# A change to a kernel

A Trainium2 kernel in raw Bass. Each change is traced through the code before it is run; then its result is given, and at the end why.

## The inputs

From the reference program:

~~~python
kernel_name = 'mk_gnn_preln_d2_gnn_r8_4e2f96'
~~~

The reference program's inputs, by name, type and shape:

~~~text
x: float32 [12500, 64]
src: int32 [400000]
dst: int32 [400000]
edge_attr_32: float32 [400000, 32]
L0_gnn_W1n: float32 [64, 128]
L0_gnn_b1n: float32 [128]
L0_gnn_W2n: float32 [128, 64]
L0_gnn_b2n: float32 [64]
L0_gnn_W1e: float32 [32, 64]
L0_gnn_b1e: float32 [64]
L0_gnn_W2e: float32 [64, 64]
L0_gnn_b2e: float32 [64]
L0_gnn_res_w: float32 [1]
L0_gnn_dp_scale: float32 [1]
L0_gnn_gamma: float32 [64]
L0_gnn_beta: float32 [64]
L1_gnn_W1: float32 [128, 64]
L1_gnn_b1: float32 [64]
L1_gnn_W2: float32 [64, 64]
L1_gnn_b2: float32 [64]
~~~

## The kernel

This version passes the check below. Parts that the changes do not touch are left out, as marked.

~~~python
from contextlib import ExitStack
import concourse.bass as bass
from concourse import mybir
F32 = mybir.dt.float32
BF16 = mybir.dt.bfloat16
I32 = mybir.dt.int32
U32 = mybir.dt.uint32
ALU = mybir.AluOpType
ACT = mybir.ActivationFunctionType
AX_X = mybir.AxisListType.X
P = 128
SC = 512
J = SC // P
NP = 125
CH = 20
GB = 4
EPS = 1e-5
SLOPE = 0.1
ROUND = 12582912.0
BIG = 3.3895313892515355e38
FLT_MAX = 3.4028234663852886e38
def stream_sizes(n_edges):
    tiles = -(-n_edges // (2 * SC))
    return tiles, tiles * SC
def build(nc, x, src_streams, dst, attr_streams, W1n, b1n, W2n, b2n, W1e, b1e, W2e, b2e,
          res_w, dp_scale, gamma, beta, W1, b1, W2, b2, out):
    N, D = x.shape
    E = dst.shape[0]
    EA = W1e.shape[0]
    HN = W1n.shape[1]
    ST, SE = stream_sizes(E)
    SEAM = E - SE
    ROW1 = 1 - 2 * SEAM
    NC = N // NP
    NCH = NC // CH
    NG = NC // GB
    GPC = CH // GB
    HC = E // P
    HT = 2 * J
    H_LAST = HC - HT * (ST - 1)
    assert NC * NP == N and NC % CH == 0 and CH == 5 * GB and HC * P == E
    assert D == 64 and EA == 32 and HN == 128 and ST % 2 == 1 and ST >= 5 and 0 < H_LAST <= HT
    assert NC <= 128 and 2 * SE + N < 2 ** 24
    node_table = nc.dram_tensor("node_table", (N, D), F32, kind="Internal").ap()
    node_table1 = nc.dram_tensor("node_table1", (N, D), F32, kind="Internal").ap()
    scan_rows = nc.dram_tensor("scan_rows", (2 * SE, D), F32, kind="Internal").ap()
    scan_rows1 = nc.dram_tensor("scan_rows1", (2 * SE, D), F32, kind="Internal").ap()
    first_rows = nc.dram_tensor("first_rows", (2 * SE + N, D), F32, kind="Internal").ap()
    same_row = nc.dram_tensor("same_row", (E,), BF16, kind="Internal").ap()
    with ExitStack() as ctx:
        ctx.enter_context(nc.allow_non_contiguous_dma(reason="columns of constants"))
        def sb(name, shape, dt=F32):
            return ctx.enter_context(nc.sbuf_tensor(name, shape, dt))
        def sem(name):
            return ctx.enter_context(nc.semaphore(name))
        def sems(name, n=2):
            return [sem(f"{name}_{i}") for i in range(n)]
        psum = ctx.enter_context(nc.psum_tensor("psum", [P, 8, SC], F32))
        bank = [psum[:, i, :] for i in range(8)]
        x_sb = sb("x_sb", [NP, NC * D])
        h_sb = sb("h_sb", [NP, NC * D])
        agg_sb = sb("agg_sb", [NP, NC * D])
        first_sb = sb("first_sb", [P, NC * D])
        sq_sb = sb("sq_sb", [NP, CH * D])
        stat_sum = sb("stat_sum", [NP, CH])
        stat_sd = sb("stat_sd", [NP, CH])
        hT_sb = [sb(f"hT_sb{i}", [P, 2 * NP]) for i in range(2)]
        hid_n_sb = [sb(f"hid_n_sb{i}", [P, GB * NP]) for i in range(2)]
# ... lines 69 to 93 left out
        before = sb("before", [NP, NP])
# ... lines 95 to 127 left out
        act_sb = sb("act_sb", [P, SC])
        const_in, dst_in, idx_in = sem("const_in"), sem("dst_in"), sem("idx_in")
        x_in = sems("x_in", NCH)
        pool_ready, dve_ready, weights_ready = sem("pool_ready"), sem("dve_ready"), sem("weights_ready")
        pool_step, pool_const = sem("pool_step"), sem("pool_const")
        prep_step, same_stored = sem("prep_step"), sem("same_stored")
        n0_dve, n0_act = sem("n0_dve"), sem("n0_act")
        n0_tp, n0_hT, n0_mm1, n0_lin, n0_hid, n0_mm2, n0_xt = [sem("n0_" + s) for s in ("tp", "hT", "mm1", "lin", "hid", "mm2", "xt")]
        table_stored, table1_stored = sem("table_stored"), sem("table1_stored")
        idx_ready = sem("idx_ready")
        attr_in, seg_in, got_in, stored = sems("attr_in"), sems("seg_in"), sems("got_in"), sems("stored")
        zeroed = sem("zeroed")
        hid_lin = sem("hid_lin")
        hid_mm, hid_ready, e_mm, e_ready, mask_done = [sem(s) for s in ("hid_mm", "hid_ready", "e_mm", "e_ready", "mask_done")]
        xT_done, msg_done, run_done, back_done, rows_ready = [sem(s) for s in ("xT_done", "msg_done", "run_done", "back_done", "rows_ready")]
        hot_ready, hist_mm, hist_added = sem("hot_ready"), sem("hist_mm"), sem("hist_added")
        plan_step, before_mm, before_ready = sem("plan_step"), sem("before_mm"), sem("before_ready")
        seam_in, seam1_in = sem("seam_in"), sem("seam1_in")
        ext_in, ext1_in = sems("ext_in", NCH), sems("ext1_in", NCH)
        n1_dve, n1_act = sem("n1_dve"), sem("n1_act")
        n1_tp, n1_hT, n1_mm, n1_first, n1_src, n1_span = [sem("n1_" + s) for s in ("tp", "hT", "mm", "first", "src", "span")]
        scattered, held_row_ready, held_mm, held_init_ready = [sem(s) for s in ("scattered", "held_row_ready", "held_mm", "held_init_ready")]
        idx1_ready = sem("idx1_ready")
        seg1_in, held_rows_in, got1_in, stored1 = sems("seg1_in"), sems("held_rows_in"), sems("got1_in"), sems("stored1")
        m01_done, lim_done, aT_done, aT_ready, held_done = [sem(s) for s in ("m01_done", "lim_done", "aT_done", "aT_ready", "held_done")]
        bT_done, pre_done, act_done, m_mm, m_ready = [sem(s) for s in ("bT_done", "pre_done", "act_done", "m_mm", "m_ready")]
        run1_done, back1_done, rows1_ready = sem("run1_done"), sem("back1_done"), sem("rows1_ready")
        n2_dve, out_stored = sem("n2_dve"), sem("out_stored")
        K0D, K0A = 6, 3
        def since(count, first):
            return not isinstance(count, int) or count >= first
        def supertiles(eng, body):
            body(0, 0, 0)
            body(1, 0, 1)
            with eng.Fori(1, ST // 2) as i:
                body(i * 2, i, 0)
                body(i * 2 + 1, i, 1)
            body(ST - 1, ST // 2, 0, True)
        def blocks(t, c0, n=CH):
            return t[0:NP, c0 * D:(c0 + n) * D].rearrange("p (c d) -> p c d", d=D)
        def over_d(col, c0):
            return col[:, c0:c0 + CH].unsqueeze(2).broadcast_to((NP, CH, D))
        def over_c(row, n=CH):
            return row[:, :].unsqueeze(1).broadcast_to((NP, n, D))
        def edge_order(ps):
            return ps[:, :].rearrange("f (j p) -> f p j", j=J)
        def products(q):
            b = 2 + 2 * (q % 2)
            return psum[0:NP, b:b + 2, 0:4 * D].rearrange("p h (i w) -> p h i w", i=2)
        def by_half(t, q):
            return t[0:NP, q * GB * D:(q + 1) * GB * D].rearrange("p (i h d) -> p h i d", i=2, h=2)
        def node_view(table):
            return table.rearrange("(p c) d -> p (c d)", p=NP)
        def tile_rows(table, t):
            return table[bass.ds(t * (2 * SC), 2 * SC), :].rearrange("(p j) d -> p (j d)", p=P)
        block = ctx.enter_context(nc.Block())
        @block.sync
        def _(sp):
            for ch in range(NCH):
                cols = slice(ch * CH * D, (ch + 1) * CH * D)
                for a, b in ((0, 112), (112, NP)):
                    sp.dma_start(x_sb[a:b, cols], node_view(x)[a:b, cols]).then_inc(x_in[ch], 16)
            sp.wait_ge(dve_ready, 1)
            sp.dma_start(dst_sb, dst.rearrange("(p c) -> p c", p=P)).then_inc(dst_in, 16)
# ... lines 192 to 194 left out
            sp.dma_start(same_row.rearrange("(p c) -> p c", p=P), same_sb[:, :]).then_inc(same_stored, 16)
            for ch in range(NCH):
                sp.wait_ge(n0_xt, (ch + 1) * GPC)
                cols = slice(ch * CH * D, (ch + 1) * CH * D)
                for a, b in ((0, 112), (112, NP)):
                    sp.dma_start(node_view(node_table)[a:b, cols], agg_sb[a:b, cols]).then_inc(table_stored, 16)
            sp.wait_ge(same_stored, 16)
            sp.wait_ge(pool_const, 1)
            def load(t, u, k):
                if since(t, 2):
                    sp.wait_ge(hid_mm, t - 1)
                    sp.nop(nofuse=True)
                sp.dma_start(attr_sb[k][:, :], attr_streams[:, bass.ds(t * SC, SC)]).then_inc(attr_in[k], 16)
                if since(t, 2):
                    sp.wait_ge(mask_done, t - 1)
                    sp.nop(nofuse=True)
                for s in range(2):
                    sp.dma_start(seg_sb[k][s:s + 1, :], same_row[bass.ds(t * SC + s * SEAM, SC)].rearrange("(a n) -> a n", a=1)).then_inc(seg_in[k], 16)
            def store(t, u, k):
                sp.dma_start(tile_rows(first_rows, t), zeros[:, :]).then_inc(zeroed, 16)
                sp.wait_ge(rows_ready, t + 1)
                sp.nop(nofuse=True)
                sp.dma_start(tile_rows(scan_rows, t), rows_sb[k][:, :]).then_inc(stored[k], 16)
# ... lines 218 to 230 left out
            sp.dma_start(seam_row[:, :], scan_rows[2 * (SEAM - 1), :].partition_broadcast(NP)).then_inc(seam_in, 16)
            for ch in range(NCH):
                sp.wait_ge(n1_src, (ch + 1) * GPC)
                cols = slice(ch * CH * D, (ch + 1) * CH * D)
                for a, b in ((0, 112), (112, NP)):
                    sp.dma_start(node_view(node_table1)[a:b, cols], agg_sb[a:b, cols]).then_inc(table1_stored, 16)
            sp.wait_ge(scattered, NC * 16)
            def load1(t, u, k):
                if since(t, 2):
                    sp.wait_ge(lim_done, t - 1)
                    sp.nop(nofuse=True)
                for s in range(2):
                    sp.dma_start(seg_sb[k][s:s + 1, :], same_row[bass.ds(t * SC + s * SEAM, SC)].rearrange("(a n) -> a n", a=1)).then_inc(seg1_in[k], 16)
                if since(t, 2):
                    sp.wait_ge(aT_done, t - 1)
                    sp.nop(nofuse=True)
                sp.dma_start(held_in[k][:, :], tile_rows(first_rows, t)).then_inc(held_rows_in[k], 16)
            def store1(t, u, k):
                sp.wait_ge(rows1_ready, t + 1)
                sp.nop(nofuse=True)
                sp.dma_start(tile_rows(scan_rows1, t), rows_sb[k][:, :]).then_inc(stored1[k], 16)
# ... lines 252 to 264 left out
            sp.dma_start(seam_row1[:, :], scan_rows1[2 * (SEAM - 1), :].partition_broadcast(NP)).then_inc(seam1_in, 16)
            for ch in range(NCH):
                sp.wait_ge(n2_dve, (ch + 1) * K2D)
                cols = slice(ch * CH * D, (ch + 1) * CH * D)
                for a, b in ((0, 112), (112, NP)):
                    sp.dma_start(node_view(out)[a:b, cols], h_sb[a:b, cols]).then_inc(out_stored, 16)
            sp.wait_ge(out_stored, 32 * NCH)
        @block.gpsimd
        def _(pool):
            pool.memset(ident[:, :], 0.0).then_inc(pool_step, 1)
            pool.memset(before[:, :], 1.0).then_inc(pool_step, 1)
            pool.memset(sel01[:, :, :], 0.0).then_inc(pool_step, 1)
            pool.memset(sel_lim[:, :, :], 0.0).then_inc(pool_step, 1)
            pool.iota(iota_i[:, :], [[1, P]], base=0, channel_multiplier=0).then_inc(pool_step, 1)
            pool.iota(node_id_i[:, :], [[1, NC]], base=0, channel_multiplier=NC).then_inc(pool_step, 1)
            pool.wait_ge(pool_step, 4)
            pool.affine_select(out=ident[:, :], in_=ident[:, :], compare_op=ALU.not_equal, fill=1.0, base=0,
                               pattern=[[-1, P]], channel_multiplier=1).then_inc(pool_ready, 1)
            pool.affine_select(out=before[:, :], in_=before[:, :], compare_op=ALU.is_gt, fill=0.0, base=0,
                               pattern=[[1, NP]], channel_multiplier=-1).then_inc(pool_ready, 1)
            pool.affine_select(out=sel01[:, :, :], in_=sel01[:, :, :], compare_op=ALU.not_equal, fill=0.5, base=0,
                               pattern=[[-1, 2], [0, D]], channel_multiplier=1).then_inc(pool_step, 1)
            pool.wait_ge(pool_step, 7)
            pool.affine_select(out=sel01[:, :, :], in_=sel01[:, :, :], compare_op=ALU.not_equal, fill=0.5, base=-2,
                               pattern=[[0, 2], [0, D]], channel_multiplier=1).then_inc(pool_ready, 1)
            pool.affine_select(out=sel_lim[:, :, :], in_=sel_lim[:, :, :], compare_op=ALU.not_equal, fill=BIG, base=0,
                               pattern=[[-1, 2], [0, D]], channel_multiplier=1).then_inc(pool_ready, 1)
            pool.memset(zeros[:, :], 0.0).then_inc(pool_const, 1)
            pool.wait_ge(table_stored, 32 * NCH)
            def gather(table, ready, used, landed, t, k):
                pool.wait_ge(ready, t + 1)
                if since(t, 2):
                    pool.wait_ge(used, t - 1)
                pool.nop(nofuse=True)
                for j in range(J):
                    for s in range(2):
                        pool.indirect_dma_start(
                            got_sb[k][:, (2 * j + s) * D:(2 * j + s + 1) * D], None, table,
                            bass.IndirectOffsetOnAxis(ap=idx_sb[k][:, s * J + j:s * J + j + 1].bitcast(U32), axis=0)
                        ).then_inc(landed[k], 16)
            supertiles(pool, lambda t, u, k, last=False: gather(node_table, idx_ready, xT_done, got_in, t, k))
            pool.wait_ge(plan_step, LAST_IDX_STEP)
            pool.wait_ge(stored[0], 16 * (ST // 2 + 1))
            pool.wait_ge(stored[1], 16 * (ST // 2))
            pool.wait_ge(table_stored, 32 * NCH)
            for c in range(NC):
                pool.indirect_dma_start(agg_sb[:, c * D:(c + 1) * D], None, scan_rows,
                                        bass.IndirectOffsetOnAxis(ap=last_idx[:, c:c + 1].bitcast(U32), axis=0)
                                        ).then_inc(ext_in[c // CH], 16)
            pool.wait_ge(zeroed, 16 * ST)
            pool.wait_ge(plan_step, PLAN_STEPS)
            for c in range(NC):
                pool.wait_ge(n1_first, c // GB + 1)
                pool.indirect_dma_start(first_rows, bass.IndirectOffsetOnAxis(ap=first_idx[:, c:c + 1].bitcast(U32), axis=0),
                                        first_sb[0:NP, c * D:(c + 1) * D], None).then_inc(scattered, 16)
            pool.wait_ge(table1_stored, 32 * NCH)
            supertiles(pool, lambda t, u, k, last=False: gather(node_table1, idx1_ready, bT_done, got1_in, t, k))
            pool.wait_ge(stored1[0], 16 * (ST // 2 + 1))
            pool.wait_ge(stored1[1], 16 * (ST // 2))
            for c in range(NC):
                pool.indirect_dma_start(agg_sb[:, c * D:(c + 1) * D], None, scan_rows1,
                                        bass.IndirectOffsetOnAxis(ap=last_idx[:, c:c + 1].bitcast(U32), axis=0)
                                        ).then_inc(ext1_in[c // CH], 16)
        @block.scalar
        def _(act):
            def const(dst_ap, src_ap):
                act.dma_start(dst_ap, src_ap).then_inc(const_in, 16)
            def column(v):
                return v.rearrange("(n a) -> n a", a=1)
# ... lines 334 to 337 left out
            const(b2n_row[:, :], b2n.partition_broadcast(NP))
            act.wait_ge(dve_ready, 2)
            for s in range(2):
                const(W1e_sb[s * EA:(s + 1) * EA, s * D:(s + 1) * D], W1e)
                const(W2e_sb[s * D:(s + 1) * D, s * D:(s + 1) * D], W2e)
                const(b1e_sb[s * D:(s + 1) * D, :], column(b1e))
                const(b2e_sb[s * D:(s + 1) * D, :], column(b2e))
                const(W2_sb[s * D:(s + 1) * D, s * D:(s + 1) * D], W2)
                const(b2_sb[s * D:(s + 1) * D, :], column(b2))
                const(Wab_sb[s * D:(s + 1) * D, 0:D], W1[0:D, :])
            for s in range(2):
                const(Wab_sb[s * D:(s + 1) * D, D:2 * D], W1[D:2 * D, :])
            const(b1_row[:, :], b1.partition_broadcast(NP))
            const(gamma_row[:, :], gamma.partition_broadcast(NP))
            const(beta_row[:, :], beta.partition_broadcast(NP))
            const(scales[:, 0:1], res_w.partition_broadcast(NP))
            const(scales[:, 1:2], dp_scale.partition_broadcast(NP))
            def squares(ch, dve_sem, d0, act_sem):
                act.wait_ge(dve_sem, d0 + 3)
                act.activation(blocks(sq_sb, 0), blocks(h_sb, ch * CH), ACT.Square).then_inc(act_sem, 1)
            def deviation(dve_sem, d0, act_sem):
                act.wait_ge(dve_sem, d0 + 4)
                act.activation(stat_sd[:, :], stat_sum[:, :], ACT.Sqrt, bias=eps_sb[0:NP, :], scale=1.0 / D).then_inc(act_sem, 1)
            def relu_chunk(ch, dve_sem, d0, act_sem):
                act.wait_ge(dve_sem, d0 + 6)
                act.activation(blocks(h_sb, ch * CH), blocks(h_sb, ch * CH), ACT.Relu).then_inc(act_sem, 1)
            def hT_copy(q, tp, mm, hT):
                act.wait_ge(tp, q + 1)
                if q >= 2:
                    act.wait_ge(mm, q - 1)
                act.activation(hT_sb[q % 2][:, :], bank[q % 2][:, 0:2 * NP], ACT.Copy).then_inc(hT, 1)
            def n0_group(q):
                hT_copy(q, n0_tp, n0_mm1, n0_hT)
                act.wait_ge(n0_mm1, q + 1)
                if q >= 2:
                    act.wait_ge(n0_mm2, q - 1)
                b = 2 + 2 * (q % 2)
                act.activation(hid_n_sb[q % 2][:, :].rearrange("h (e n) -> h e n", e=2), psum[:, b:b + 2, 0:2 * NP],
                               ACT.Identity, bias=b1n_sb[:, :]).then_inc(n0_lin, 1)
            act.wait_ge(dve_ready, 3)
            act.wait_ge(const_in, 16 * N_CONSTS)
            for ch in range(NCH + 1):
                for g in range(GPC):
                    if ch:
                        n0_group((ch - 1) * GPC + g)
                    if ch < NCH and g == 0:
                        squares(ch, n0_dve, K0D * ch, n0_act)
                    if ch < NCH and g == 1:
                        deviation(n0_dve, K0D * ch, n0_act)
                    if ch < NCH and g == 2:
                        relu_chunk(ch, n0_dve, K0D * ch, n0_act)
            def rows_copy(t, u, k, back, store_sem, ready):
                act.wait_ge(back, t + 1)
                if since(u, 1):
                    act.wait_ge(store_sem[k], u * 16)
                act.activation(rows_sb[k][:, :], bank[6][:, :], ACT.Copy).then_inc(ready, 1)
            def edge_mlp(t):
                act.wait_ge(hid_mm, t + 1)
                if since(t, 1):
                    act.wait_ge(e_mm, t)
                act.activation(hid_sb[:, :], bank[0][:, :], ACT.Identity, bias=b1e_sb[:, :]).then_inc(hid_lin, 1)
                act.wait_ge(e_mm, t + 1)
                if since(t, 1):
                    act.wait_ge(msg_done, t)
                act.activation(eT_sb[:, :], bank[1][:, :], ACT.Identity, bias=b2e_sb[:, :]).then_inc(e_ready, 1)
            def layer0(t, u, k, last=False):
                if since(t, 1):
                    rows_copy(t - 1, u + k - 1, 1 - k, back_done, stored, rows_ready)
                if not last:
                    edge_mlp(t + 1)
            edge_mlp(0)
            supertiles(act, layer0)
            rows_copy(ST - 1, ST // 2, 0, back_done, stored, rows_ready)
            act.wait_ge(before_mm, 1)
            act.activation(before_sb[:, :], bank[7][0:NP, 0:1], ACT.Copy).then_inc(before_ready, 1)
            def n1_source(q):
                act.wait_ge(n1_first, q + 1)
                act.activation(by_half(agg_sb, q), products(q)[:, :, :, D:2 * D], ACT.Copy).then_inc(n1_src, 1)
            for ch in range(NCH + 1):
                d0 = K1D * ch
                for g in range(GPC):
                    if ch:
                        q = (ch - 1) * GPC + g
                        hT_copy(q, n1_tp, n1_mm, n1_hT)
                        if q:
                            n1_source(q - 1)
                    if ch < NCH and g == 0:
                        squares(ch, n1_dve, d0 + N1_LN0, n1_act)
                    if ch < NCH and g == 1:
                        deviation(n1_dve, d0 + N1_LN0, n1_act)
                    if ch < NCH and g == 2:
                        squares(ch, n1_dve, d0 + N1_LN1, n1_act)
                    if ch < NCH and g == 3:
                        deviation(n1_dve, d0 + N1_LN1, n1_act)
                    if ch < NCH and g == 4:
                        relu_chunk(ch, n1_dve, d0 + N1_LN1, n1_act)
            n1_source(NG - 1)
            act.wait_ge(n1_span, 1)
            act.wait_ge(dve_ready, 4)
            act.activation(held_row[0:1, D:P], bank[7][0:1, 0:D], ACT.Copy).then_inc(held_row_ready, 1)
            act.wait_ge(held_mm, 1)
            act.activation(held_init[:, :], bank[5][:, 0:1], ACT.Copy).then_inc(held_init_ready, 1)
            def a_copy(t):
                act.wait_ge(aT_done, t + 1)
                if since(t, 1):
                    act.wait_ge(held_done, t)
                act.activation(aT_sb[:, :].rearrange("f (p j) -> f p j", j=J), edge_order(bank[4]), ACT.Copy).then_inc(aT_ready, 1)
            def layer1(t, u, k, last=False):
                act.wait_ge(pre_done, t + 1)
                if since(t, 1):
                    act.wait_ge(m_mm, t)
                act.activation(act_sb[:, :], pre_sb[:, :], ACT.Relu).then_inc(act_done, 1)
                if since(t, 1):
                    rows_copy(t - 1, u + k - 1, 1 - k, back1_done, stored1, rows1_ready)
                if not last:
                    a_copy(t + 1)
                act.wait_ge(m_mm, t + 1)
                if since(t, 1):
                    act.wait_ge(run1_done, t)
                act.activation(msg_sb[:, :], bank[5][:, :], ACT.Identity, bias=b2_sb[:, :]).then_inc(m_ready, 1)
            a_copy(0)
            supertiles(act, layer1)
            rows_copy(ST - 1, ST // 2, 0, back1_done, stored1, rows1_ready)
        @block.tensor
        def _(pe):
            pe.wait_ge(pool_ready, 4)
            pe.wait_ge(const_in, 16 * N_CONSTS)
            pe.wait_ge(weights_ready, 1)
            def transposes(q, h_ready, h_count, hT, tp):
                pe.wait_ge(h_ready, h_count)
                if q >= 2:
                    pe.wait_ge(hT, q - 1)
                for i in range(2):
                    c = q * GB + 2 * i
                    last = pe.transpose(bank[q % 2][:, i * NP:(i + 1) * NP], h_sb[:, c * D:(c + 2) * D], ident[0:NP, 0:NP])
                last.then_inc(tp, 1)
            def n0_first(q):
                pe.wait_ge(n0_hT, q + 1)
                if q >= 2:
                    pe.wait_ge(n0_lin, q - 1)
                for half in range(2):
                    last = pe.matmul(bank[2 + 2 * (q % 2) + half][:, 0:2 * NP], W1n_sb[half * D:(half + 1) * D, :],
                                     hT_sb[q % 2][half * D:(half + 1) * D, :], start=True, stop=True)
                last.then_inc(n0_mm1, 1)
            def n0_second(q):
                pe.wait_ge(n0_hid, q + 1)
                if q >= 2:
                    pe.wait_ge(n0_xt, q - 1)
                for c in range(GB):
                    at = (c % 2) * 2 * NP + (c // 2) * NP
                    last = pe.matmul(bank[6 + q % 2][0:NP, c * D:(c + 1) * D], hid_n_sb[q % 2][:, at:at + NP], W2n_sb[:, :],
                                     start=True, stop=True)
                last.then_inc(n0_mm2, 1)
            for q in range(NG + 2):
                if q < NG:
                    transposes(q, n0_act, K0A * (q // GPC + 1), n0_hT, n0_tp)
                if 0 < q <= NG:
                    n0_first(q - 1)
# ... lines 496 to 499 left out
            def mask(sel, b, k):
                return pe.matmul(bank[b][:, :], sel[:, :, :].rearrange("r s d -> r (s d)"), seg_sb[k][:, :], start=True, stop=True)
            def transpose_rows(b, rows):
                for j in range(J):
                    last = pe.transpose(bank[b][:, j * P:(j + 1) * P], rows(j), ident[:, :])
                return last
            def gathered(k):
                return lambda j: got_sb[k][:, j * P:(j + 1) * P]
            def scanned(k):
                return lambda j: run_sb[k][:, :].rearrange("f (p j) -> f p j", j=J)[:, :, j]
            def histogram(t, n):
                pe.wait_ge(hot_ready, t * 2 + 2)
                if since(t, 1):
                    pe.wait_ge(hist_added, t)
                for c in range(n):
                    last = pe.matmul(bank[5][0:NP, 0:NC], hot_hi[:, c, :], hot_lo[:, c, :], start=(c == 0), stop=(c == n - 1))
                last.then_inc(hist_mm, 1)
            def edge_mlp(t, u, k):
                pe.wait_ge(attr_in[k], u * 16 + 16)
                if since(t, 1):
                    pe.wait_ge(hid_lin, t)
                pe.matmul(bank[0][:, :], W1e_sb[:, :], attr_sb[k][:, :], start=True, stop=True).then_inc(hid_mm, 1)
                pe.wait_ge(hid_ready, t + 1)
                if since(t, 1):
                    pe.wait_ge(e_ready, t)
                pe.matmul(bank[1][:, :], W2e_sb[:, :], hid_sb[:, :], start=True, stop=True).then_inc(e_mm, 1)
            def back(t, k, run, rows, done):
                pe.wait_ge(run, t + 1)
                if since(t, 1):
                    pe.wait_ge(rows, t)
                transpose_rows(6, scanned(k)).then_inc(done, 1)
# ... lines 531 to 551 left out
            def n1_products(q):
                pe.wait_ge(n1_hT, q + 1)
                if q >= 2:
                    pe.wait_ge(n1_first, q - 1)
                if q >= 2:
                    pe.wait_ge(n1_src, q - 1)
                for c in range(GB):
                    half = c % 2
                    last = pe.matmul(bank[2 + 2 * (q % 2) + half][0:NP, (c // 2) * 2 * D:(c // 2 + 1) * 2 * D],
                                     hT_sb[q % 2][half * D:(half + 1) * D, (c // 2) * NP:(c // 2 + 1) * NP],
                                     Wab_sb[half * D:(half + 1) * D, :], start=True, stop=True)
                last.then_inc(n1_mm, 1)
            def n1_seam(q):
                pe.wait_ge(n1_first, q + 1)
                for c in range(q * GB, (q + 1) * GB):
                    last = pe.matmul(bank[7][0:1, 0:D], span_plan[:, c:c + 1], first_sb[0:NP, c * D:(c + 1) * D],
                                     start=(c == 0), stop=(c == NC - 1))
                return last
            pe.wait_ge(plan_step, PLAN_STEPS)
            for q in range(NG + 2):
                if 0 < q <= NG and q % GPC == 0:
                    n1_products(q - 1)
                if q < NG:
                    transposes(q, n1_act, K1A * (q // GPC + 1), n1_hT, n1_tp)
                if 0 < q <= NG and q % GPC != 0:
                    n1_products(q - 1)
                if q > 1:
                    last = n1_seam(q - 2)
            last.then_inc(n1_span, 1)
            pe.wait_ge(held_row_ready, 1)
            pe.wait_ge(dve_ready, 4)
            pe.matmul(bank[5][:, 0:1], held_row[:, :], one_sb[:, :], start=True, stop=True).then_inc(held_mm, 1)
            pe.wait_ge(held_init_ready, 1)
            pe.wait_ge(n1_first, NG)
            pe.wait_ge(n1_src, NG)
            def held_part(t, u, k):
                pe.wait_ge(seg1_in[k], u * 32 + 32)
                if since(t, 1):
                    pe.wait_ge(held_done, t)
                mask(sel01, 0, k).then_inc(m01_done, 1)
                pe.wait_ge(held_rows_in[k], u * 16 + 16)
                if since(t, 1):
                    pe.wait_ge(aT_ready, t)
                transpose_rows(4, lambda j: held_in[k][:, j * P:(j + 1) * P]).then_inc(aT_done, 1)
            def layer1(t, u, k, last=False):
                pe.wait_ge(got1_in[k], u * (HT * 16) + HT * 16)
# ... lines 598 to 615 left out
        def _(dve):
            V = nc.vector
# ... lines 618 to 621 left out
            V.memset(W2_sb[:, :], 0.0).then_inc(dve_ready, 1)
            V.memset(eps_sb[:, :], EPS).then_inc(dve_ready, 1)
            V.memset(ones_plan, 1.0)
            V.memset(one_sb[:, :], 1.0)
            V.memset(held_row[:, :], 0.0)
            V.memset(counts[:, :], 0.0)
            for k in range(2):
                last = V.memset(seg_sb[k][:, :], 1.0)
            last.then_inc(dve_ready, 1)
            def norm_chunk(ch, src_blocks, dve_sem, act_sem, kd, d0, ka, a0, beside):
                hc = blocks(h_sb, ch * CH)
                D0, A0 = kd * ch + d0, ka * ch + a0
                V.tensor_reduce(stat_sum[:, :], src_blocks, AX_X, ALU.add).then_inc(dve_sem, 1)
                dve.wait_ge(dve_sem, D0 + 1)
                V.tensor_scalar(stat_sum[:, :], stat_sum[:, :], 1.0 / D, None, ALU.mult).then_inc(dve_sem, 1)
                dve.wait_ge(dve_sem, D0 + 2)
                V.tensor_tensor(hc, src_blocks, over_d(stat_sum, 0), ALU.subtract).then_inc(dve_sem, 1)
                beside()
                dve.wait_ge(act_sem, A0 + 1)
                V.tensor_reduce(stat_sum[:, :], blocks(sq_sb, 0), AX_X, ALU.add).then_inc(dve_sem, 1)
                dve.wait_ge(act_sem, A0 + 2)
                V.reciprocal(stat_sd[:, :], stat_sd[:, :]).then_inc(dve_sem, 1)
                dve.wait_ge(dve_sem, D0 + 5)
                V.tensor_tensor(hc, hc, over_d(stat_sd, 0), ALU.mult).then_inc(dve_sem, 1)
            def leaky(t, ready):
                V.scalar_tensor_tensor(t[:, :], t[:, :], SLOPE, t[:, :], ALU.mult, ALU.max).then_inc(ready, 1)
            def n0_hidden(q):
                dve.wait_ge(n0_lin, q + 1)
                leaky(hid_n_sb[q % 2], n0_hid)
            def n0_rows(q):
                dve.wait_ge(n0_mm2, q + 1)
                V.tensor_tensor(blocks(agg_sb, q * GB, GB), bank[6 + q % 2][0:NP, 0:GB * D].rearrange("p (c d) -> p c d", d=D),
                                over_c(b2n_row, GB), ALU.add).then_inc(n0_xt, 1)
            def n0_group(ch, g):
                if ch:
                    q = (ch - 1) * GPC + g
                    n0_hidden(q)
                    if q:
                        n0_rows(q - 1)
            def prepare(n):
                if n == 0:
                    dve.wait_ge(const_in, 16 * N_CONSTS)
                    V.tensor_tensor(Wab_sb[:, 0:D], Wab_sb[:, 0:D], Wab_sb[:, D:2 * D], ALU.subtract).then_inc(weights_ready, 1)
                    dve.wait_ge(pool_step, 6)
                    V.tensor_copy(iota_b[:, :], iota_i[:, :])
                    dve.wait_ge(dst_in, 32)
                    V.tensor_tensor(same_sb[:, 1:HC], dst_sb[:, 1:HC], dst_sb[:, 0:HC - 1], ALU.is_equal)
                    V.tensor_tensor(same_sb[:, 0:1], dst_sb[:, 0:1], prev_sb[:, :], ALU.is_equal).then_inc(prep_step, 1)
                if n == 1:
                    dve.wait_ge(prep_step, 1)
                    V.tensor_scalar(same_sb[:, :], same_sb[:, :], 2.0, -1.0, ALU.mult, ALU.add).then_inc(prep_step, 1)
                    V.tensor_scalar(quot_sb, dst_sb, 1.0 / NC, -(NC - 1) / (2.0 * NC), ALU.mult, ALU.add).then_inc(prep_step, 1)
                    dve.wait_ge(prep_step, 3)
                    V.tensor_scalar(quot_sb, quot_sb, ROUND, ROUND, ALU.add, ALU.subtract).then_inc(prep_step, 1)
                    dve.wait_ge(prep_step, 4)
                    V.tensor_copy(hi_sb[:, :], quot_sb).then_inc(prep_step, 1)
                    V.scalar_tensor_tensor(lo_sb[:, :], quot_sb, -float(NC), dst_sb, ALU.mult, ALU.add).then_inc(prep_step, 1)
            for ch in range(NCH + 1):
                n0_group(ch, 0)
                if ch < NCH:
                    dve.wait_ge(x_in[ch], 32)
                    norm_chunk(ch, blocks(x_sb, ch * CH), n0_dve, n0_act, K0D, 0, K0A, 0, lambda: n0_group(ch, 1))
                else:
                    n0_group(ch, 1)
                for g in range(2, GPC):
                    n0_group(ch, g)
                    if g == 3 and ch < NCH:
                        prepare(ch)
            n0_rows(NG - 1)
            dve.wait_ge(idx_in, 16)
            def copy_idx(t, k, ready):
                V.tensor_copy(idx_sb[k][:, :], idx_all[:, bass.ds(t * HT, HT)]).then_inc(ready, 1)
            copy_idx(0, 0, idx_ready)
            copy_idx(1, 1, idx_ready)
            dve.wait_ge(prep_step, 6)
            def one_hot(out_t, col, t, n, width):
                V.tensor_tensor(out_t[:, 0:n, :], iota_b[:, 0:width].unsqueeze(1).broadcast_to((P, n, width)),
                                col[:, bass.ds(t * HT, n)].unsqueeze(2).broadcast_to((P, n, width)), ALU.is_equal).then_inc(hot_ready, 1)
            def edge_hidden(t):
                dve.wait_ge(hid_lin, t + 1)
                leaky(hid_sb, hid_ready)
            def layer0(t, u, k, last=False):
                dve.wait_ge(xT_done, t + 1)
                dve.wait_ge(e_ready, t + 1)
                V.tensor_tensor(msg_sb[:, :].rearrange("f (p j) -> f p j", j=J), eT_sb[:, :].rearrange("f (p j) -> f p j", j=J),
                                edge_order(bank[2 + k]), ALU.mult).then_inc(msg_done, 1)
                copy_idx(t + 2, k, idx_ready)
                dve.wait_ge(mask_done, t + 1)
# ... lines 710 to 714 left out
                start = run_sb[1 - k][:, SC - 1:SC] if since(t, 1) else 0.0
                V.tensor_tensor_scan(run_sb[k][:, :], bank[4][:, :], msg_sb[:, :], start, ALU.mult, ALU.add).then_inc(run_done, 1)
                if not last:
                    edge_hidden(t + 1)
# ... lines 719 to 724 left out
                if since(t, 1):
                    dve.wait_ge(hist_added, t)
                V.tensor_tensor(counts[:, :], counts[:, :], bank[5][0:NP, 0:NC], ALU.add).then_inc(hist_added, 1)
            edge_hidden(0)
            supertiles(dve, layer0)
            steps = [0]
            def step(ins):
                steps[0] += 1
                ins.then_inc(plan_step, 1)
                dve.wait_ge(plan_step, steps[0])
            dve.wait_ge(hist_added, ST)
            step(V.tensor_reduce(row_sum[:, :], counts[:, :], AX_X, ALU.add))
            dve.wait_ge(before_ready, 1)
            step(V.tensor_tensor_scan(ends_plan, ones_plan, counts[:, :], before_sb[:, :], ALU.mult, ALU.add))
            step(V.tensor_scalar(in1_plan, ends_plan, float(SEAM + 1), float(ROW1), ALU.is_ge, ALU.mult))
            step(V.tensor_scalar(t0_plan, ends_plan, 2.0, -2.0, ALU.mult, ALU.add))
            step(V.tensor_tensor(t0_plan, t0_plan, in1_plan, ALU.add))
            step(V.tensor_scalar(last_idx[:, :], t0_plan, 0.0, None, ALU.max))
            assert steps[0] == LAST_IDX_STEP
            step(V.tensor_scalar(any_plan, counts[:, :], 1.0, None, ALU.min))
            step(V.tensor_tensor(starts_plan, ends_plan, counts[:, :], ALU.subtract))
            step(V.tensor_scalar(t0_plan, starts_plan, float(SEAM), float(ROW1), ALU.is_ge, ALU.mult))
            step(V.scalar_tensor_tensor(t0_plan, starts_plan, 2.0, t0_plan, ALU.mult, ALU.add))
            step(V.tensor_scalar(t1_plan, node_id_i[:, :], float(2 * SE), None, ALU.add))
            step(V.tensor_tensor(t0_plan, t0_plan, t1_plan, ALU.subtract))
            step(V.tensor_tensor(t0_plan, t0_plan, any_plan, ALU.mult))
            step(V.tensor_tensor(first_idx[:, :], t0_plan, t1_plan, ALU.add))
            step(V.tensor_scalar(t0_plan, starts_plan, float(SEAM), None, ALU.is_lt))
            step(V.tensor_scalar(t1_plan, ends_plan, float(SEAM), None, ALU.is_gt))
            step(V.tensor_tensor(span_plan, t0_plan, t1_plan, ALU.mult))
            step(V.tensor_scalar(low_plan, span_plan, -1.0, BIG, ALU.add, ALU.mult))
            step(V.tensor_scalar(coef_plan, any_plan, scales[:, 0:1], scales[:, 1:2], ALU.mult, ALU.mult))
            assert steps[0] == PLAN_STEPS
            def n1_group(ch, g):
                if ch:
                    n1_firsts((ch - 1) * GPC + g)
            def n1_firsts(q):
                dve.wait_ge(n1_mm, q + 1)
                V.tensor_tensor(by_half(first_sb, q), products(q)[:, :, :, 0:D],
                                b1_row[:, :].unsqueeze(1).unsqueeze(1).broadcast_to((NP, 2, 2, D)), ALU.add).then_inc(n1_first, 1)
            dve.wait_ge(seam_in, 16)
            for ch in range(NCH + 1):
                if ch < NCH:
                    c0 = ch * CH
                    n1_count = [K1D * ch]
                    def link(ins):
                        n1_count[0] += 1
                        ins.then_inc(n1_dve, 1)
                        dve.wait_ge(n1_dve, n1_count[0])
                    ag, hc, xc = blocks(agg_sb, c0), blocks(h_sb, c0), blocks(x_sb, c0)
                    link(V.tensor_tensor(blocks(sq_sb, 0), over_d(span_plan, c0), over_c(seam_row), ALU.mult))
                    dve.wait_ge(ext_in[ch], CH * 16)
                    link(V.tensor_tensor(ag, ag, blocks(sq_sb, 0), ALU.add))
                    link(V.tensor_tensor(ag, ag, over_d(coef_plan, c0), ALU.mult))
                    link(V.tensor_tensor(ag, ag, hc, ALU.add))
                    n1_group(ch, 0)
                    norm_chunk(ch, ag, n1_dve, n1_act, K1D, N1_LN0, K1A, 0, lambda: n1_group(ch, 1))
                    dve.wait_ge(n1_dve, K1D * ch + N1_LN0 + 6)
                    n1_count[0] += 6
                    link(V.tensor_tensor(hc, hc, over_c(gamma_row), ALU.mult))
                    n1_group(ch, 2)
                    link(V.tensor_tensor(hc, hc, over_c(beta_row), ALU.add))
                    link(V.tensor_tensor(xc, xc, hc, ALU.add))
                    norm_chunk(ch, xc, n1_dve, n1_act, K1D, N1_LN1, K1A, 2, lambda: n1_group(ch, 3))
                    n1_group(ch, 4)
                    n1_count[0] += 6
                    assert n1_count[0] == K1D * (ch + 1)
                else:
                    for g in range(GPC):
                        n1_group(ch, g)
            copy_idx(0, 0, idx1_ready)
            copy_idx(1, 1, idx1_ready)
            dve.wait_ge(held_init_ready, 1)
            def hold(t, k):
                dve.wait_ge(aT_ready, t + 1)
                dve.wait_ge(m01_done, t + 1)
                if since(t, 2):
                    dve.wait_ge(pre_done, t - 1)
                if since(t, 1):
                    dve.wait_ge(held_done, t)
                start = held_sb[1 - k][:, SC - 1:SC] if since(t, 1) else held_init[:, :]
                V.tensor_tensor_scan(held_sb[k][:, :], bank[0][:, :], aT_sb[:, :], start, ALU.mult, ALU.add).then_inc(held_done, 1)
            def layer1(t, u, k, last=False):
                dve.wait_ge(bT_done, t + 1)
# ... lines 809 to 811 left out
                V.tensor_tensor(pre_sb[:, :].rearrange("f (p j) -> f p j", j=J), held_sb[k][:, :].rearrange("f (p j) -> f p j", j=J),
                                edge_order(bank[2 + k]), ALU.add).then_inc(pre_done, 1)
                copy_idx(t + 2, k, idx1_ready)
                if not last:
# ... lines 816 to 826 left out
            dve.wait_ge(seam1_in, 16)
            for ch in range(NCH):
                c0 = ch * CH
                n2_count = [K2D * ch]
                def link2(ins):
                    n2_count[0] += 1
                    ins.then_inc(n2_dve, 1)
                    dve.wait_ge(n2_dve, n2_count[0])
                ag, hc, xc, sq = blocks(agg_sb, c0), blocks(h_sb, c0), blocks(x_sb, c0), blocks(sq_sb, 0)
                link2(V.tensor_tensor(sq, over_d(span_plan, c0), over_c(seam_row1), ALU.mult))
                link2(V.tensor_tensor(sq, sq, over_d(low_plan, c0), ALU.add))
                link2(V.memset(hc, 0.0))
                dve.wait_ge(ext1_in[ch], CH * 16)
                link2(V.tensor_tensor(ag, ag, sq, ALU.max))
                link2(V.tensor_scalar(sq, ag, FLT_MAX, None, ALU.is_le))
                link2(V.scalar_tensor_tensor(sq, ag, -FLT_MAX, sq, ALU.is_ge, ALU.mult))
                link2(V.tensor_tensor(sq, sq, over_d(any_plan, c0), ALU.mult))
                link2(V.copy_predicated(hc, sq.bitcast(U32), ag))
                link2(V.tensor_tensor(hc, hc, xc, ALU.add))
                assert n2_count[0] == K2D * (ch + 1)
N_CONSTS = 26
LAST_IDX_STEP = 6
PLAN_STEPS = 19
N1_LN0, N1_LN1 = 4, 13
K1D, K1A = 19, 5
K2D = 9
def kernel(**inputs):
    import numpy as _np
    import concourse.bacc as _bacc
    from concourse import mybir as _mybir
    from concourse.bass_utils import run_bass_kernel_spmd as _run
    src, dst, attr = (_np.asarray(inputs[n]) for n in ("src", "dst", "edge_attr_32"))
    n_edges = dst.shape[0]
    tiles, length = stream_sizes(n_edges)
    seam = n_edges - length
    src_streams = _np.stack([src[:length], src[seam:]]).reshape(2, tiles, P, J).transpose(2, 1, 0, 3).reshape(P, -1)
    attr_streams = _np.concatenate([attr[:length].T, attr[seam:].T])
    host = {"x": inputs["x"], "src_streams": src_streams, "dst": dst, "attr_streams": attr_streams}
    for name in ("W1n", "b1n", "W2n", "b2n", "W1e", "b1e", "W2e", "b2e", "res_w", "dp_scale", "gamma", "beta"):
        host[name] = inputs["L0_gnn_" + name]
    for name in ("W1", "b1", "W2", "b2"):
        host[name] = inputs["L1_gnn_" + name]
    nc = _bacc.Bacc("TRN2", target_bir_lowering=False, num_devices=1)
    arrays, args = {}, []
    for name, a in host.items():
        a = _np.ascontiguousarray(a)
        arrays[f"in_{name}"] = a
        args.append(nc.dram_tensor(f"in_{name}", a.shape, _mybir.dt.from_np(a.dtype), kind="ExternalInput").ap())
    shape = _np.asarray(inputs["x"]).shape
    result = nc.dram_tensor("result", shape, _mybir.dt.float32, kind="ExternalOutput").ap()
    build(nc, *args, result)
    return _run(nc, [arrays], core_ids=[0]).results[0]["result"]
~~~

## The check

Each version is built for the chip and then run in the instruction-level simulator with its race detector on. The run must end, and the outputs must be finite and agree with the reference within bounds. A version can fail by a data race, a semaphore race, a deadlock, NaN or inf, wrong values, a read of memory that it has not written, or a refusal by the build. The simulator fills memory that was never written with NaN and refuses most reads of bytes that still belong to an earlier tile.

## Change 1, to the kernel above

~~~diff
--- before.py
+++ after.py
@@ -153,7 +153,7 @@
         bT_done, pre_done, act_done, m_mm, m_ready = [sem(s) for s in ("bT_done", "pre_done", "act_done", "m_mm", "m_ready")]
         run1_done, back1_done, rows1_ready = sem("run1_done"), sem("back1_done"), sem("rows1_ready")
         n2_dve, out_stored = sem("n2_dve"), sem("out_stored")
-        K0D, K0A = 6, 3
+        K0D, K0A = 7, 2
         def since(count, first):
             return not isinstance(count, int) or count >= first
         def supertiles(eng, body):
@@ -352,14 +352,11 @@
             const(beta_row[:, :], beta.partition_broadcast(NP))
             const(scales[:, 0:1], res_w.partition_broadcast(NP))
             const(scales[:, 1:2], dp_scale.partition_broadcast(NP))
-            def squares(ch, dve_sem, d0, act_sem):
-                act.wait_ge(dve_sem, d0 + 3)
-                act.activation(blocks(sq_sb, 0), blocks(h_sb, ch * CH), ACT.Square).then_inc(act_sem, 1)
             def deviation(dve_sem, d0, act_sem):
-                act.wait_ge(dve_sem, d0 + 4)
+                act.wait_ge(dve_sem, d0 + 5)
                 act.activation(stat_sd[:, :], stat_sum[:, :], ACT.Sqrt, bias=eps_sb[0:NP, :], scale=1.0 / D).then_inc(act_sem, 1)
             def relu_chunk(ch, dve_sem, d0, act_sem):
-                act.wait_ge(dve_sem, d0 + 6)
+                act.wait_ge(dve_sem, d0 + 7)
                 act.activation(blocks(h_sb, ch * CH), blocks(h_sb, ch * CH), ACT.Relu).then_inc(act_sem, 1)
             def hT_copy(q, tp, mm, hT):
                 act.wait_ge(tp, q + 1)
@@ -375,17 +372,16 @@
                 act.activation(hid_n_sb[q % 2][:, :].rearrange("h (e n) -> h e n", e=2), psum[:, b:b + 2, 0:2 * NP],
                                ACT.Identity, bias=b1n_sb[:, :]).then_inc(n0_lin, 1)
             act.wait_ge(dve_ready, 3)
-            act.wait_ge(const_in, 16 * N_CONSTS)
-            for ch in range(NCH + 1):
+            for step in range(NCH + 2):
+                if step == 2:
+                    act.wait_ge(const_in, 16 * N_CONSTS)
                 for g in range(GPC):
-                    if ch:
-                        n0_group((ch - 1) * GPC + g)
-                    if ch < NCH and g == 0:
-                        squares(ch, n0_dve, K0D * ch, n0_act)
-                    if ch < NCH and g == 1:
-                        deviation(n0_dve, K0D * ch, n0_act)
-                    if ch < NCH and g == 2:
-                        relu_chunk(ch, n0_dve, K0D * ch, n0_act)
+                    if step >= 2:
+                        n0_group((step - 2) * GPC + g)
+                    if step < NCH and g == 1:
+                        deviation(n0_dve, K0D * step, n0_act)
+                    if step < NCH and g == 2:
+                        relu_chunk(step, n0_dve, K0D * step, n0_act)
             def rows_copy(t, u, k, back, store_sem, ready):
                 act.wait_ge(back, t + 1)
                 if since(u, 1):
@@ -421,12 +417,8 @@
                         hT_copy(q, n1_tp, n1_mm, n1_hT)
                         if q:
                             n1_source(q - 1)
-                    if ch < NCH and g == 0:
-                        squares(ch, n1_dve, d0 + N1_LN0, n1_act)
                     if ch < NCH and g == 1:
                         deviation(n1_dve, d0 + N1_LN0, n1_act)
-                    if ch < NCH and g == 2:
-                        squares(ch, n1_dve, d0 + N1_LN1, n1_act)
                     if ch < NCH and g == 3:
                         deviation(n1_dve, d0 + N1_LN1, n1_act)
                     if ch < NCH and g == 4:
@@ -462,7 +454,6 @@
         def _(pe):
             pe.wait_ge(pool_ready, 4)
             pe.wait_ge(const_in, 16 * N_CONSTS)
-            pe.wait_ge(weights_ready, 1)
             def transposes(q, h_ready, h_count, hT, tp):
                 pe.wait_ge(h_ready, h_count)
                 if q >= 2:
@@ -568,6 +559,7 @@
                                      start=(c == 0), stop=(c == NC - 1))
                 return last
             pe.wait_ge(plan_step, PLAN_STEPS)
+            pe.wait_ge(weights_ready, 1)
             for q in range(NG + 2):
                 if 0 < q <= NG and q % GPC == 0:
                     n1_products(q - 1)
@@ -636,12 +628,14 @@
                 V.tensor_scalar(stat_sum[:, :], stat_sum[:, :], 1.0 / D, None, ALU.mult).then_inc(dve_sem, 1)
                 dve.wait_ge(dve_sem, D0 + 2)
                 V.tensor_tensor(hc, src_blocks, over_d(stat_sum, 0), ALU.subtract).then_inc(dve_sem, 1)
+                dve.wait_ge(dve_sem, D0 + 3)
+                V.tensor_tensor(blocks(sq_sb, 0), hc, hc, ALU.mult).then_inc(dve_sem, 1)
                 beside()
+                dve.wait_ge(dve_sem, D0 + 4)
+                V.tensor_reduce(stat_sum[:, :], blocks(sq_sb, 0), AX_X, ALU.add).then_inc(dve_sem, 1)
                 dve.wait_ge(act_sem, A0 + 1)
-                V.tensor_reduce(stat_sum[:, :], blocks(sq_sb, 0), AX_X, ALU.add).then_inc(dve_sem, 1)
-                dve.wait_ge(act_sem, A0 + 2)
                 V.reciprocal(stat_sd[:, :], stat_sd[:, :]).then_inc(dve_sem, 1)
-                dve.wait_ge(dve_sem, D0 + 5)
+                dve.wait_ge(dve_sem, D0 + 6)
                 V.tensor_tensor(hc, hc, over_d(stat_sd, 0), ALU.mult).then_inc(dve_sem, 1)
             def leaky(t, ready):
                 V.scalar_tensor_tensor(t[:, :], t[:, :], SLOPE, t[:, :], ALU.mult, ALU.max).then_inc(ready, 1)
@@ -652,9 +646,9 @@
                 dve.wait_ge(n0_mm2, q + 1)
                 V.tensor_tensor(blocks(agg_sb, q * GB, GB), bank[6 + q % 2][0:NP, 0:GB * D].rearrange("p (c d) -> p c d", d=D),
                                 over_c(b2n_row, GB), ALU.add).then_inc(n0_xt, 1)
-            def n0_group(ch, g):
-                if ch:
-                    q = (ch - 1) * GPC + g
+            def n0_group(step, g):
+                if step >= 2:
+                    q = (step - 2) * GPC + g
                     n0_hidden(q)
                     if q:
                         n0_rows(q - 1)
@@ -676,17 +670,17 @@
                     dve.wait_ge(prep_step, 4)
                     V.tensor_copy(hi_sb[:, :], quot_sb).then_inc(prep_step, 1)
                     V.scalar_tensor_tensor(lo_sb[:, :], quot_sb, -float(NC), dst_sb, ALU.mult, ALU.add).then_inc(prep_step, 1)
-            for ch in range(NCH + 1):
-                n0_group(ch, 0)
-                if ch < NCH:
-                    dve.wait_ge(x_in[ch], 32)
-                    norm_chunk(ch, blocks(x_sb, ch * CH), n0_dve, n0_act, K0D, 0, K0A, 0, lambda: n0_group(ch, 1))
+            for step in range(NCH + 2):
+                n0_group(step, 0)
+                if step < NCH:
+                    dve.wait_ge(x_in[step], 32)
+                    norm_chunk(step, blocks(x_sb, step * CH), n0_dve, n0_act, K0D, 0, K0A, 0, lambda: n0_group(step, 1))
                 else:
-                    n0_group(ch, 1)
+                    n0_group(step, 1)
                 for g in range(2, GPC):
-                    n0_group(ch, g)
-                    if g == 3 and ch < NCH:
-                        prepare(ch)
+                    n0_group(step, g)
+                    if g == 3 and step >= 2:
+                        prepare(step - 2)
             n0_rows(NG - 1)
             dve.wait_ge(idx_in, 16)
             def copy_idx(t, k, ready):
@@ -779,15 +773,15 @@
                     link(V.tensor_tensor(ag, ag, hc, ALU.add))
                     n1_group(ch, 0)
                     norm_chunk(ch, ag, n1_dve, n1_act, K1D, N1_LN0, K1A, 0, lambda: n1_group(ch, 1))
-                    dve.wait_ge(n1_dve, K1D * ch + N1_LN0 + 6)
-                    n1_count[0] += 6
+                    dve.wait_ge(n1_dve, K1D * ch + N1_LN0 + 7)
+                    n1_count[0] += 7
                     link(V.tensor_tensor(hc, hc, over_c(gamma_row), ALU.mult))
                     n1_group(ch, 2)
                     link(V.tensor_tensor(hc, hc, over_c(beta_row), ALU.add))
                     link(V.tensor_tensor(xc, xc, hc, ALU.add))
-                    norm_chunk(ch, xc, n1_dve, n1_act, K1D, N1_LN1, K1A, 2, lambda: n1_group(ch, 3))
+                    norm_chunk(ch, xc, n1_dve, n1_act, K1D, N1_LN1, K1A, 1, lambda: n1_group(ch, 3))
                     n1_group(ch, 4)
-                    n1_count[0] += 6
+                    n1_count[0] += 7
                     assert n1_count[0] == K1D * (ch + 1)
                 else:
                     for g in range(GPC):
@@ -847,8 +841,8 @@
 N_CONSTS = 26
 LAST_IDX_STEP = 6
 PLAN_STEPS = 19
-N1_LN0, N1_LN1 = 4, 13
-K1D, K1A = 19, 5
+N1_LN0, N1_LN1 = 4, 14
+K1D, K1A = 21, 3
 K2D = 9
 def kernel(**inputs):
     import numpy as _np
~~~

### Trace

1. The hunks, in order.
- `K0D, K0A = 7, 2`: counts per chunk of `n0_dve` and `n0_act`.
- ACT: `squares` is deleted; `deviation` waits for d0+5 and `relu_chunk` for d0+7.
- ACT n0 loop: `range(NCH + 2)`, groups two steps behind the norm, `const_in` wait moved to step 2.
- ACT n1 loop: both `squares` calls go.
- PE: `weights_ready` wait moves from the start to just before the n1 loop.
- `norm_chunk`: VectorE squares `hc` into `sq_sb`; waits are renumbered.
- DVE n0 loop: skew of two; `prepare(step - 2)`.
- DVE n1: 6 becomes 7, and the second a0 becomes 1.
- `N1_LN0, N1_LN1 = 4, 14`, `K1D, K1A = 21, 3`.

2. Counts inside `norm_chunk`. The increments are: reduce 1, scale 2, subtract 3, square 4, reduce 5, reciprocal 6, multiply 7. The square waits for D0+3, the second reduce for D0+4, the final multiply for D0+6. `deviation` waits for d0+5, the variance sum. `relu_chunk` waits for d0+7, the normalised block. Each wait names its producer.

3. ACT counts. In n0 a chunk gives deviation 1 and relu 2. `transposes(q, n0_act, K0A * (q // GPC + 1)` asks 2 for q=0 and 4 for q=5, the relu of the owning chunk. In n1 the order is deviation 1, deviation 2, relu 3. The reciprocals wait for `A0 + 1` with a0 0 and 1, thus 3ch+1 and 3ch+2; the transposes wait for 3(ch+1). These agree.

4. n1 DVE counts. Four links give 4, the norm 11, three links 14, the norm 21. That matches LN0=4, LN1=14 and K1D=21. The explicit wait is 21ch+4+7, and `n1_count` grows by 7 twice, so the assert holds. For ch=1 the first link waits for 22, after 21 earlier increments.

5. Do the scratch buffers race without ACT's squares? `sq_sb` is now written and read by VectorE alone in these phases, and the Trainium skill warns that a VectorE read after write needs a semaphore; D0+3 guards `hc` and D0+4 guards `sq_sb`. Overwriting `sq_sb` in the next chunk follows a read whose count was already waited for through D0+6. `stat_sum` is overwritten by the second reduce only after D0+4, past the subtract's read; the next chunk's overwrite follows the `act_sem` wait covering ACT's read. ACT rewrites `stat_sd` only after the next norm's count 5, later than the multiply that read it. All closed.

6. Is the new operand legal? `V.tensor_tensor(blocks(sq_sb, 0), hc, hc, ALU.mult)` takes FP32 SBUF operands of [125, 20, 64], both inputs starting in one quadrant, and has no PSUM input. The shapes match the old ACTIVATE. No space is added.

7. Can the n0 pipeline lock up? Take NCH=4 as an illustration, with GPC=5. Steps 0 and 1 only normalise chunks 0 and 1; ACT performs deviation and relu without PE. At step 2, ACT g0 does `n0_group(0)`: PE transposes 0 with `n0_act` at 2, ACT copies, PE transposes 1 and runs `n0_first(0)`, ACT raises `n0_lin`, DVE runs `n0_hidden(0)`. The norm of chunk 2 reaches its square, then `beside()` does group 1. Its `n0_lin` comes from ACT's group 1, placed before `deviation`. Its `n0_rows(0)` needs `n0_mm2` 1. The second-matmul call sites lie in lines left out, but `n0_second(0)` needs only `n0_hid` 1, already raised. ACT's deviation then gets count 5.

8. A boundary and the end. `transposes(5)` needs `n0_act` 4, reached in step 1, before chunk 0's groups begin; the old skew obtained it during those groups. In step 3, q=5..9 work beside chunk 3's norm, with chunk 2's relu already issued in step 2. Steps 4 and 5 have no norm and handle q=10..19. `n0_rows(NG - 1)` closes q=19. Both engines visit the same groups in the same order. No cycle appears.

9. Does removing PE's early `weights_ready` wait expose `Wab_sb`? `prepare(0)` now runs in step 2 after groups that need PE, so the old wait would have blocked; it is gone there. The printed PE reader of `Wab_sb` is `n1_products`, below the new wait. `W1n_sb`, `W2n_sb` and the edge weights are covered by PE's `const_in` wait, and the zero fills of the edge weights precede their loads through `dve_ready, 2`.

10. Was the old wait also covering the memset rows of `seg_sb`, read by `mask`? The row loads follow `same_stored`, which follows the store of `same_sb`, produced under `prep_step` after those memsets on DVE. The exact SP wait is among lines left out. Independently, PE waits for `n0_hid`, raised by later DVE work. That orders the memsets before the masks.

11. Does DVE read `b2n_row` too early? `n0_rows(0)` at step 2, g1, now precedes the `const_in` wait in `prepare(0)` at g3. It first waits for `n0_mm2`, raised by PE after PE's own `const_in` wait; `n0_lin` similarly follows ACT's step-2 wait. The constants have landed on every schedule.

12. Is ACT safe before `const_in`? Steps 0 and 1 read only `h_sb`, `stat_sum` and `eps_sb`; the last is ordered by `act.wait_ge(dve_ready, 3)`. The first use of `b1n_sb` is in step 2, behind the moved wait.

13. `prepare` gets n=0..NCH-1, as before, and both working halves run if NCH is at least 2. `dst_sb` and `quot_sb` look like views whose declarations are left out. The old `prepare(1)` already ran among n0 groups, so those groups' buffers shared time with `dst_sb`; the later place introduces no new class of n0 writer. SP's x loads precede its waits on preparation, so no cycle with `x_in` forms. The loop variable `step` in DVE is rebound by `def step` only after every lambda has run.

14. n1 order. ACT g1 does `hT_copy`, then `n1_source` for the group DVE finished as group 0, then `deviation`; DVE's group 1 needs only that copy and PE before count 5. At g3, `n1_source` needs group 2, which DVE does before its second norm; `deviation` then follows group 3. At g4, relu needs only deviation 2 and the multiply. This advances for first, middle and last chunks.

15. No fault was found. The riskiest access is the early `b2n_row` read, closed by `dve.wait_ge(n0_mm2, q + 1)` with PE's prior constants wait. A small risk stays in aliases and SP lines that are left out. The forecast is that the version passes.

Verdict before the run: it passes the check (chance of passing: 90 in 100).

### Result

The version passed the check.

## Why change 1 passed

A near version deadlocked:

~~~text
DeadlockException: Deadlock detected!
simulate(): machine quiescent with 22 timeline(s) still parked — deadlock:
  core 0 I-1684: parked on SemWait { wait: SyncWait { sync_type: semaphore, id: 117, ant_name: Some("n0_tp"), wait_mode: sem_ge_imm, wait_value: Some(1), wait_reg: None }, receive_overhead_ns: 8 }
  core 0 I-2146: parked on SemWait { wait: SyncWait { sync_type: semaphore, id: 110, ant_name: Some("weights_ready"), wait_mode: sem_ge_imm, wait_value: Some(1), wait_reg: None }, receive_overhead_ns: 12 }
[cut]
~~~

From that version to this one:

~~~diff
--- before.py
+++ after.py
@@ -455,5 +455,4 @@
             pe.wait_ge(pool_ready, 4)
             pe.wait_ge(const_in, 16 * N_CONSTS)
-            pe.wait_ge(weights_ready, 1)
             def transposes(q, h_ready, h_count, hT, tp):
                 pe.wait_ge(h_ready, h_count)
@@ -561,4 +560,5 @@
                 return last
             pe.wait_ge(plan_step, PLAN_STEPS)
+            pe.wait_ge(weights_ready, 1)
             for q in range(NG + 2):
                 if 0 < q <= NG and q % GPC == 0:
~~~

The place most easily broken is the PE wait on `weights_ready`. The change moves its only printed increment, in `prepare(0)`, from the first pass of the DVE loop, where no group ran, to `if g == 3 and step >= 2`. Four `n0_group` calls with work now precede it.

`n0_hidden(0)` needs `n0_lin` 1. ACT raises that after `hT_copy(0)` has met `n0_tp` 1, which comes from PE's `transposes(0)`. With `pe.wait_ge(weights_ready, 1)` before the transposes, the cycle is PE, ACT, DVE, PE. The near version's message names two sides: I-1684 parked on `n0_tp` at 1 and I-2146 on `weights_ready` at 1. The DVE side is likely the wait on `n0_lin`; its entry is not in the printed part.

Here the wait stands after `pe.wait_ge(plan_step, PLAN_STEPS)`, ahead of `n1_products`, the printed PE reader of `Wab_sb`. PE can therefore serve the n0 groups first. In the kernel before the change the early wait was harmless because `prepare(0)` ran before any group.

The rule, taken from the code and the message, is that an engine must not wait for an increment that its own later work has to release. The new VectorE square is kept right by the waits on D0+3 and D0+4.

The trace in hindsight. The forecast was right. Step 9 decided it: `prepare(0)` comes "after groups that need PE, so the old wait would have blocked". The near run bears this out. Steps 7 and 8 supply the progress argument, and step 11 rightly orders the early `b2n_row` read through PE's `const_in` wait and `n0_mm2`. 

Step 7 relied on left-out call sites of `n0_second`, step 10 in part on a left-out SP wait, and step 13 on `dst_sb` and `quot_sb`, whose declarations are left out. The pass settles these in the simulator only; a run on a chip was not run.

To carry over. When a software pipeline is skewed and a preparation step moves behind work of the skewed stages, check every engine that waits for that preparation: its wait must stand after the work which the preparing engine needs first, and still before the first reader of the prepared data.
